# A change to a kernel

A Trainium2 kernel in raw Bass. Each change is traced through the code before it is run; then its result is given, and at the end why.

## The inputs

From the reference program:

~~~python
kernel_name = 'mk_xattn_ffn_d4_seqx_r8_f832e8'
~~~

The reference program's inputs, by name, type and shape:

~~~text
x: float32 [8, 256, 128]
ctx_768: float32 [8, 512, 96]
L0_xattn_Wq: float32 [128, 128]
L0_xattn_bq: float32 [128]
L0_xattn_Wk: float32 [96, 128]
L0_xattn_bk: float32 [128]
L0_xattn_Wv: float32 [96, 128]
L0_xattn_bv: float32 [128]
L0_xattn_Wo: float32 [128, 128]
L0_xattn_bo: float32 [128]
L0_xattn_ln_gamma: float32 [128]
L0_xattn_ln_beta: float32 [128]
L0_ffn_ln_g: float32 [128]
L0_ffn_ln_b: float32 [128]
L0_ffn_rW: float32 [128, 8]
L0_ffn_rb: float32 [8]
L0_ffn_W1: float32 [8, 128, 256]
L0_ffn_b1: float32 [8, 256]
L0_ffn_W2: float32 [8, 256, 128]
L0_ffn_b2: float32 [8, 128]
L1_xattn_W_d2v: float32 [128, 96]
L1_xattn_b_d2v: float32 [128]
L1_xattn_W_img: float32 [128, 128]
L1_xattn_b_img: float32 [128]
L1_xattn_W_txt: float32 [128, 128]
L1_xattn_b_txt: float32 [128]
L1_xattn_W_att0: float32 [64, 128]
L1_xattn_b_att0: float32 [64]
L1_xattn_W_att1: float32 [64, 128]
L1_xattn_b_att1: float32 [64]
L1_xattn_W_f1: float32 [512, 256]
L1_xattn_b_f1: float32 [512]
L1_xattn_W_f2: float32 [128, 512]
L1_xattn_b_f2: float32 [128]
L1_ffn_ln_g: float32 [128]
L1_ffn_ln_b: float32 [128]
L1_ffn_attn_w: float32 [128, 128]
L1_ffn_attn_b: float32 [128]
L1_ffn_gate_w: float32 [128, 8]
L1_ffn_w1: float32 [8, 128, 512]
L1_ffn_b1: float32 [8, 512]
L1_ffn_w2: float32 [8, 512, 128]
L1_ffn_b2: float32 [8, 128]
L1_ffn_next_w: float32 [128, 128]
L1_ffn_next_b: float32 [128]
L2_xattn_Wq: float32 [128, 512]
L2_xattn_Wk: float32 [96, 512]
L2_xattn_Wv: float32 [96, 512]
L2_xattn_Wo: float32 [512, 128]
L2_xattn_bo: float32 [128]
L2_ffn_W_Q: float32 [128, 128]
L2_ffn_W_K: float32 [128, 128]
L2_ffn_W_O: float32 [128, 128]
L2_ffn_W_inv: float32 [128, 128]
L2_ffn_V_fwd: float32 [8, 128, 64]
L2_ffn_W_fwd: float32 [8, 128, 64]
L2_ffn_U_fwd: float32 [8, 128, 64]
L2_ffn_b_fwd: float32 [8, 128]
L2_ffn_V_inv: float32 [8, 128, 64]
L2_ffn_W_inv_exp: float32 [8, 128, 64]
L2_ffn_U_inv: float32 [8, 128, 64]
L2_ffn_b_inv: float32 [8, 128]
L2_ffn_router_w1: float32 [128, 128]
L2_ffn_router_b1: float32 [128]
L2_ffn_router_w2: float32 [8, 128]
L2_ffn_router_b2: float32 [8]
L2_ffn_alpha_bi: float32 []
L2_ffn_expert_bias: float32 [8]
L3_xattn_Wq: float32 [128, 1024]
L3_xattn_Wk: float32 [96, 1024]
L3_xattn_Wv: float32 [96, 1024]
L3_xattn_Wo: float32 [1024, 128]
L3_xattn_bo: float32 [128]
L3_ffn_Wr: float32 [128, 8]
L3_ffn_br: float32 [8]
L3_ffn_W1: float32 [8, 128, 128]
L3_ffn_b1: float32 [8, 128]
L3_ffn_W2: float32 [8, 128, 128]
L3_ffn_b2: float32 [8, 128]
~~~

## The kernel

This version passes the check below. Parts that the changes do not touch are left out, as marked.

~~~python
from collections import namedtuple
from contextlib import ExitStack
import concourse.bass as bass
import numpy as np
from concourse import mybir
F32 = mybir.dt.float32
F32R = mybir.dt.float32r
BF16 = mybir.dt.bfloat16
I32 = mybir.dt.int32
ALU = mybir.AluOpType
ACT = mybir.ActivationFunctionType
AX = mybir.AxisListType
P = 128
B, T, D = 8, 256, 128
S, DC = 512, 96
N = B * T
TILES = N // P
TPB = T // P
KT = S // P
# ... lines 20 to 42 left out
    def __init__(self, engine, sem, per_turn=0):
        self.engine, self.sem, self.per_turn = engine, sem, per_turn
# ... lines 45 to 54 left out
class Scope:
# ... lines 56 to 59 left out
    def sb(self, name, shape, dtype=F32):
        return self.ctx.enter_context(self.nc.sbuf_tensor(f"{self.name}_{name}", shape, dtype))
    def ps(self, name, shape=(P, 512), dtype=F32):
        return self.ctx.enter_context(self.nc.psum_tensor(f"{self.name}_{name}_ps", list(shape), dtype))
# ... lines 64 to 82 left out
    for first, end in runs:
        e.sem_clear(range(first, end))
def wait(e, sem, count):
    if not isinstance(count, int) or count > 0:
        e.wait_ge(sem, count)
# ... lines 88 to 96 left out
def bcast(ap, shape):
    return ap.to_broadcast(shape)
# ... lines 99 to 237 left out
def l0_attention(nc, g, a):
    HEADS, HD = 16, 8
    GROUPS, GH = 4, 4
    STEPS = GROUPS * KT
    STACK = 4 * D
    with ExitStack() as ctx:
# ... lines 244 to 257 left out
        ident = s.sb("ident", [P, P], F32R)
        own_slot = s.sb("own_slot", [P, 2])
        eps = s.sb("eps", [P, TPB])
        zT = s.sb("zT", [P, T])
# ... lines 262 to 271 left out
        k_rows = s.sb("k_rows", [P, KT, D])
# ... lines 273 to 288 left out
        sc = [s.ps(f"scores{i}", (P, 2 * 512)) for i in range(2)]
# ... lines 290 to 482 left out
        def _(e):
# ... lines 484 to 587 left out
            def scores(b, n):
# ... lines 589 to 593 left out
                for half in range(2):
                    rows = slice(64 * half, 64 * half + 64)
# ... lines 596 to 598 left out
            def weighted(b, n):
# ... lines 600 to 607 left out
                for j in range(GH):
                    last = e.matmul(pvps[grp % 2][32 * j:32 * j + 32, 0:T], v[:, t, GH * grp + j, :],
                                    prob[n % 4][:, j * T:(j + 1) * T], start=t == 0, stop=t == KT - 1,
                                    tile_position=(0, 32 * j))
# ... lines 612 to 776 left out
        def _(e):
# ... lines 778 to 831 left out
            def context_top(b):
                e.tensor_reduce(g.ctx_tops[:, b:b + 1], g.ctxT[0:DC, b * S:(b + 1) * S], AX.X, ALU.max,
                                apply_absolute_value=True).then_inc(m.ctx_measured, 1)
# ... lines 835 to 879 left out
            def keep_qS(b, i, w):
                e.wait_ge(m.q_turned, 2 * b + i + 1)
                wait(e, m.scores_ready, STEPS * (b - 1) + 8 * i + 8)
                turned = work[w][:, :].bitcast(F32R).rearrange("p (g q) -> p g q", q=T)
# ... lines 884 to 1015 left out
class FirstChunk:
    TILES = 4
# ... lines 1018 to 1028 left out
        self.zT = s.sb("zT", [P, CT * P])
        self.z_hi, self.z_lo = s.sb("z_hi0", [P, CT * P], F32R), s.sb("z_lo0", [P, CT * P], F32R)
        self.logits = s.sb("logits", [P, CT, E])
        self.top = s.sb("red0", [P, CT])
# ... lines 1033 to 1042 left out
        self.zT = s.sb("zT", [P, N])
        self.top = s.sb("top", [P, 2 * B])
        self.img_top = s.sb("img_top", [P, B])
        self.avg = s.sb("avg", [P, B])
def l0_ffn(nc, g, a):
    HF = 256
    FT = HF // P
# ... lines 1050 to 1066 left out
    with ExitStack() as ctx:
        s = Scope(nc, ctx, "l0f")
        first = g.l0_first
# ... lines 1070 to 1074 left out
        zT = first.zT
# ... lines 1076 to 1175 left out
        def _(e):
# ... lines 1177 to 1260 left out
            def turn_l2(name, first, count):
                chain_free(name)
                for i, (_, src) in enumerate(g.to_turn[first:first + count]):
                    rows, cols = src.shape
# ... lines 1265 to 1270 left out
            def spread(name, i):
# ... lines 1272 to 1366 left out
        def _(e):
# ... lines 1368 to 1404 left out
            def keep_l2(name, first, count):
                e.wait_ge(m.chain_filled, filled(name))
                for i, (to, src) in enumerate(g.to_turn[first:first + count]):
                    rows, cols = src.shape
# ... lines 1409 to 1502 left out
        def _(e):
# ... lines 1504 to 1611 left out
            def largest(name, i):
                e.wait_ge(m.chain_filled, filled(name))
                e.tensor_reduce(one_top[:, i:i + 1], chain[0:1, 0:P], AX.X, ALU.max).then_inc(m.top_found, 1)
                e.wait_ge(m.top_found, i + 1)
                e.tensor_scalar(one_step[:, i:i + 1], one_top[:, i:i + 1], 1e-8, 1.0 / 127.0, ALU.max, ALU.mult
                                ).then_inc(m.step_ready, 1)
# ... lines 1618 to 1627 left out
            def sum_weights():
# ... lines 1629 to 1685 left out
            def top_of_rows(c):
                e.wait_ge(m.next_z_ready, CT * (c + 1))
                e.tensor_reduce(l1.top[:, B + c:B + c + 1], next_z[:, :, :].rearrange("p t d -> p (t d)"), AX.X, ALU.max,
                                apply_absolute_value=True).then_inc(m.next_top_ready, 1)
# ... lines 1690 to 1792 left out
        self.scores_ready = s.sem(f"{name}_scores_ready")
# ... lines 1794 to 1797 left out
        self.turned = s.sem(f"{name}_turned")
# ... lines 1799 to 1857 left out
class LastExperts:
    K = 2
    EARLY = B - 1
    def __init__(self, s, g, a):
        K = self.K
        self.g, self.a = g, a
        self.early = Choice(s, g, "early", self.EARLY, K)
        self.final = Choice(s, g, "final", 1, K)
# ... lines 1866 to 1876 left out
        at = (b % 2 * self.K + k) * D
# ... lines 1878 to 1881 left out
        choice, at = (self.early, b) if b < self.EARLY else (self.final, 0)
        first, second = self.a["L3_ffn_W1"], self.a["L3_ffn_W2"]
# ... lines 1884 to 1924 left out
    def scalar_second_bias(self, e, src, first, count, turn):
        e.wait_ge(self.m.b2_chosen, turn)
        e.activation(self.b2[:, first:first + count, :], src[:, 0:count * D].rearrange("p (b d) -> p b d", d=D), ACT.Copy,
                     scale=1.0 / self.K).then_inc(self.m.b2_kept, 1)
    def scalar_hidden(self, e, b, src):
# ... lines 1930 to 1933 left out
        for k in range(self.K):
            e.activation(self.h[b % 2][:, k, :], src[:, k * T:(k + 1) * T], ACT.Gelu,
                         bias=self.b1[:, k, b:b + 1]).then_inc(self.m.h_kept, 1)
# ... lines 1937 to 1946 left out
def wide_attention(nc, g, name, HEADS, wq, wk, wv, wo, bo, last_tiles, last_tokens, a=None):
    HD = 64
    SCALE = HD ** -0.5
    C = HEADS // 2
    UNITS = 4
# ... lines 1952 to 1954 left out
    with ExitStack() as scope:
# ... lines 1956 to 1969 left out
        pT = [s.sb(f"probT{i}", [P, KT, 2, T]) for i in range(2)]
# ... lines 1971 to 1974 left out
        sps = s.ps("scores", (P, UNITS * 512))
# ... lines 1976 to 2002 left out
        def late_rows():
            rows = tps[0][:, 0:len(last_tiles) * P]
# ... lines 2005 to 2070 left out
        def _(e):
# ... lines 2072 to 2087 left out
            def project_v(b, c, side, out=None):
                out = work[1] if out is None else out
                half = slice(c // KT * 512, (c // KT + 1) * 512)
# ... lines 2091 to 2096 left out
            def scores(b, c, halves=range(TPB)):
# ... lines 2098 to 2100 left out
                for i in halves:
# ... lines 2102 to 2109 left out
                    for k, (q, key) in enumerate(((q_hi, k_hi), (q_hi, k_lo), (q_lo, k_hi))):
                        for h in range(2):
                            rows = slice(HD * h, HD * h + HD)
# ... lines 2113 to 2115 left out
            def turned(b, c, u, out):
# ... lines 2117 to 2411 left out
        def _(e):
# ... lines 2413 to 2425 left out
            def invert(b, c, i):
                at = slot(c, 2 * i)
                e.wait_ge(m.exp_ready, UNITS * (C * b + c) + 2 * i + 2)
                e.reciprocal(rinv[:, at:at + 2], rsum[:, at:at + 2]).then_inc(m.rinv_ready, 1)
            def keep_turned(b, c, u, src):
                n = C * b + c
                e.wait_ge(m.turned, UNITS * n + u + 1)
                wait(e, m.o_ready, n - 1)
                e.tensor_copy(pT[c % 2][:, :, u % 2, u // 2 * P:u // 2 * P + P],
                              src[:, :].rearrange("p (t q) -> p t q", q=P)).then_inc(m.pT_kept_dve, 1)
            def keep_o(b, c):
                e.wait_ge(m.o_ready, C * b + c + 1)
                e.tensor_copy(oT[:, c, :], work[0][:, 0:T]).then_inc(m.o_kept, 1)
# ... lines 2439 to 2547 left out
def l1_ffn(nc, g, a):
    FF = 512
    FT = FF // P
    MB = TILES // E
    PAIR = 2
    NT = PAIR * MB
    TURNS = E // PAIR
    W = MB * P
# ... lines 2556 to 2559 left out
    HALF = B // 2
    BATCHES = [u + HALF * m for u in range(TURNS) for m in range(MB)]
    with ExitStack() as ctx:
# ... lines 2563 to 2567 left out
        sc = s.sb("out_scale", [P, 1])
# ... lines 2569 to 2575 left out
        zT = s.sb("zT", [P, NT * P])
# ... lines 2577 to 2583 left out
        weights = SplitWeights(s, g, a, ("2q", "2k", "2v"))
        ahead = Ahead(s, g, NT)
        turn_ps, mix_ps = s.ps("turned"), s.ps("mixed")
        hps = [s.ps(f"h{i}") for i in range(HBANKS)]
        yps = [s.ps(f"y{i}") for i in range(PAIR)]
        ops = s.ps("o")
# ... lines 2590 to 2645 left out
        def _(e):
# ... lines 2647 to 2666 left out
            def mix(u):
# ... lines 2668 to 2675 left out
                e.matmul(mix_ps[:, :], g.l1_attn_w[:, :], zT[:, :], start=False, stop=True).then_inc(m.xa_ready, 1)
# ... lines 2677 to 2695 left out
            def next_layer(u):
# ... lines 2697 to 2700 left out
                last.then_inc(m.o_ready, 1)
# ... lines 2702 to 2739 left out
        def _(e):
            def shift(i):
                hb, xb = batch_of(i)
                e.activation(hb, hb, ACT.Identity, scale=inverse[:, HID:HID + 1], bias=g.magic[:, :]).then_inc(m.shifted, 1)
# ... lines 2744 to 2748 left out
            def keep_xa(u):
                e.wait_ge(m.xa_ready, u + 1)
                wait(e, m.h_ready, HB * (u - 1))
                e.activation(xaT[u % 2][:, :], mix_ps[:, :], ACT.Identity, bias=g.l1_attn_b[:, 0:1]).then_inc(m.xaT_ready, 1)
            def gelus(u, j):
                for f in range(FT):
# ... lines 2755 to 2758 left out
                    e.activation(h[:, j, f, :], hps[at % HBANKS][:, (n % 2) * W:(n % 2 + 1) * W], ACT.Gelu,
                                 bias=g.l1_b1[:, (PAIR * u + j) * FT + f:(PAIR * u + j) * FT + f + 1]).then_inc(m.h_kept, 1)
# ... lines 2761 to 2786 left out
        def _(e):
# ... lines 2788 to 2823 left out
            def keep_y(u, j):
                e.wait_ge(m.y_ready, PAIR * u + j + 1)
                wait(e, m.o_ready, u)
                b2 = PAIR * u + j
                e.tensor_scalar(yT[:, j * W:(j + 1) * W], yps[j][:, 0:W], g.l1_b2[:, b2:b2 + 1], None, ALU.add).then_inc(m.yT_ready, 1)
            def add_bias(u):
                e.wait_ge(m.o_ready, u + 1)
                wait(e, m.x_updated, PAIR * u)
                e.tensor_tensor(og[:, :, :], ops[:, :].rearrange("p (i d) -> p i d", d=D),
                                bcast(g.l1_next_b[:, :].unsqueeze(1), [P, NT, D]), ALU.add).then_inc(m.biased_ready, 1)
# ... lines 2834 to 2840 left out
            e.tensor_tensor(sc[:, :], step[:, HID:HID + 1], wscale[:, f2:f2 + 1], ALU.mult).then_inc(m.scale_ready, 1)
# ... lines 2842 to 2886 left out
            e.wait_ge(weights.w_lo_ready, len(weights.names))
def l2_ffn(nc, g, a):
    C = 4
    CT = 4
    W = CT * P
    TURNS = TILES // CT
    ROWS = 64
    with ExitStack() as outer:
# ... lines 2895 to 2906 left out
        with ExitStack() as ctx:
# ... lines 2908 to 2910 left out
            ident = s.sb("ident", [P, P], F32R)
            zero = s.sb("zero", [P, D])
            PARTS = [(0, TILES - CT), (TILES - CT, TILES)]
            scale = s.sb("scale", [P, 2, TILES])
            red = [s.sb(f"red{k}", [P, 2, TILES]) for k in range(4)]
            bias = s.sb("bias", [P, E])
# ... lines 2917 to 2923 left out
            weights = SplitWeights(s, g, a, ("3q", "3k", "3v"))
# ... lines 2925 to 2949 left out
            def _(e):
# ... lines 2951 to 2955 left out
                e.tensor_copy(w_st[:, :, ROWS:P], bcast(zero[:, 0:1].unsqueeze(2), [P, TILES, P - ROWS])).then_inc(m.zeroed, 1)
# ... lines 2957 to 2975 left out
                e.wait_ge(weights.w_lo_ready, len(weights.names))
            @block.tensor
            def _(e):
# ... lines 2979 to 2998 left out
                for step in range(1, TURNS + 3):
# ... lines 3000 to 3004 left out
                    if 0 <= c < TURNS:
                        chunk = g.zT[:, c * W:(c + 1) * W]
# ... lines 3007 to 3036 left out
            def _(e):
                for step in range(1, TURNS + 2):
# ... lines 3039 to 3045 left out
                    if 0 <= c < TURNS:
                        e.wait_ge(m.iq_ready, c + 1)
                        e.activation(qT[1][:, c * W:(c + 1) * W], ring[place[c, "iq"]][:, :], ACT.Copy).then_inc(m.iq_kept, 1)
                        for r in range(2):
# ... lines 3050 to 3052 left out
                            e.activation(hT[r][c % 2][:, :], ring[place[c, f"h{r}"]][:, :], ACT.Gelu,
                                         bias=g.l2_rb1[:, 0:1]).then_inc(m.h_kept, 1)
# ... lines 3055 to 3061 left out
            def _(e):
# ... lines 3063 to 3068 left out
                e.tensor_copy(ident[:, :], g.ident).then_inc(m.ident_ready, 1)
# ... lines 3070 to 3097 left out
                def shift(n):
# ... lines 3099 to 3104 left out
                    e.tensor_tensor(shifted[:, :, lo:hi, :], biased[:, :, lo:hi, :],
                                    bcast(red[0][:, :, lo:hi].unsqueeze(3), shape(n)), ALU.subtract).then_inc(m.shifted_ready, 1)
# ... lines 3107 to 3133 left out
        with ExitStack() as ctx:
# ... lines 3135 to 3148 left out
            ops = s.ps("out")
            ups = s.ps("update")
# ... lines 3151 to 3194 left out
            def _(e):
                def products(u, n):
# ... lines 3197 to 3201 left out
                    pair = slice(c * P, (c + 1) * P)
# ... lines 3203 to 3219 left out
                def out(u, n):
# ... lines 3221 to 3223 left out
                    at = slice(c * P, (c + 1) * P)
                    if n == 0:
                        e.matmul(ops[:, :], b_parts[:, :], wT[:, u * W:(u + 1) * W], start=True, stop=False)
                    e.wait_ge(m.prod_hi_ready, STEPS * u + n + 1)
                    e.matmul(ops[:, :], u_hi[r][:, at], prod_hi[n % 2], start=False, stop=False)
                    e.matmul(ops[:, :], u_lo[r][:, at], prod_hi[n % 2], start=False, stop=False)
# ... lines 3230 to 3236 left out
                    last = e.matmul(ops[:, :], u_hi[r][:, at], prod_lo[n % 2][:, :], start=False, stop=n == STEPS - 1)
# ... lines 3238 to 3273 left out
            def _(e):
# ... lines 3275 to 3282 left out
                def keep_o(u):
                    e.wait_ge(m.prod_used, STEPS * (u + 1))
                    if u < TURNS - 1:
                        e.activation(oT[:, :], ops[:, :], ACT.Copy).then_inc(m.oT_kept, 1)
                    else:
                        for half in (slice(0, W // 2), slice(W // 2, W)):
                            e.activation(oT[:, half], ops[:, half], ACT.Copy).then_inc(m.oT_kept, 1)
# ... lines 3290 to 3371 left out
QW = ["d2v", "img", "txt", "att0", "att1", "f1", "f2"]
def l1_attention(nc, g, a):
    FT = 4
    INV_SQRT = 1.0 / np.sqrt(D)
    with ExitStack() as outer:
        so = Scope(nc, outer, "l1a")
        l1 = g.l1
        q, wscale, step, inverse, top = l1.q, l1.wscale, l1.step, l1.inverse, l1.top
        CTX, VIS, IMG, Z, FUSED, HID = range(6)
        img, avg, zT = l1.img, l1.avg, l1.zT
# ... lines 3382 to 3384 left out
        with ExitStack() as ctx:
# ... lines 3386 to 3388 left out
            ORDER = [(0, 0), (1, 0), (2, 0), (3, 0), (0, 1)]
            for b in range(4, B):
                ORDER += [(b, 0), (b - 3, 1)]
            ORDER += [(b, 1) for b in range(B - 3, B)]
            AT = {which: n for n, which in enumerate(ORDER)}
            KEPT_K, KEPT_ROWS = 2, 4
            ENDS = (0, STEPS - 1)
# ... lines 3396 to 3404 stand in the diff
            shift_z = s.sb("shifted_z", [P, 2 * T])
# ... lines 3406 to 3412 stand in the diff
            rinv = s.sb("rinv", [P, 4 * TPB])
            prob = [[s.sb(f"prob{i}{k}", [P, S]) for k in range(TPB)] for i in range(2)]
            pT = [s.sb(f"probT{i}", [P, KT, T]) for i in range(2)]
            kT_ps, kr_ps, f_ps, ops = s.ps("kT"), s.ps("k_rows"), s.ps("f"), s.ps("o")
# ... lines 3417 to 3430 stand in the diff
            @block.vector
            def _(e):
                def quantise_i(b):
                    if b == 0:
                        e.wait_ge(m.first_shifted, 1)
                    else:
                        e.wait_ge(m.i_shifted, b)
                    e.tensor_scalar(qi[:, b * S:(b + 1) * S], shift_i[b % 2][:, :], MAGIC, None, ALU.subtract
                                    ).then_inc(m.quantised_i, 1)
                def quantise_z(u):
                    if u == 0:
                        e.wait_ge(m.first_shifted_z, 1)
                    else:
                        e.wait_ge(m.z_shifted, u)
                    e.tensor_scalar(qz[:, u * 2 * T:(u + 1) * 2 * T], shift_z[:, :], MAGIC, None, ALU.subtract
# ... lines 3446 to 3463 stand in the diff
                    e.tensor_reduce(rmax[:, column(n, k)], sps[k][:, :], AX.X, ALU.max, negate=True).then_inc(m.max_ready, 1)
                def invert(n, k):
                    e.wait_ge(m.exp_ready, TPB * n + k + 1)
                    e.reciprocal(rinv[:, column(n, k)], rsum[:, column(n, k)]).then_inc(m.rinv_ready, 1)
                    if n in ENDS:
                        p = prob[n % 2][k]
                        e.wait_ge(m.rinv_ready, TPB * n + k + 1)
# ... lines 3471 to 3493 stand in the diff
                    if n == -1:
                        quantise_z(1)
                    if n + 1 < STEPS:
# ... lines 3497 to 3505 stand in the diff
                    for u in range(2, B // 2):
                        if AT[2 * u, 0] - 4 == n:
                            quantise_z(u)
                    if n + 1 < STEPS:
# ... lines 3510 to 3516 stand in the diff
                quantise_i(0)
                e.scalar_tensor_tensor(out=kT_sc[:, 0:1], in0=step[:, IMG:IMG + 1], scalar=INV_SQRT, in1=w("att0"),
                                       op0=ALU.mult, op1=ALU.mult).then_inc(m.scales_ready, 1)
                e.scalar_tensor_tensor(out=kT_sc[:, 1:2], in0=step[:, IMG:IMG + 1], scalar=INV_SQRT, in1=w("att1"),
                                       op0=ALU.mult, op1=ALU.mult).then_inc(m.scales_ready, 1)
                for r in range(R):
                    e.tensor_scalar(kT_bias[:, r:r + 1], g.l1_batt[r][:, 0:1], INV_SQRT, None, ALU.mult).then_inc(m.scales_ready, 1)
                e.tensor_tensor(sc[:, 2:3], step[:, Z:Z + 1], w("txt"), ALU.mult).then_inc(m.scales_ready, 1)
# ... lines 3525 to 3535 stand in the diff
                    if n == 0:
# ... lines 3537 to 3544 stand in the diff
                def shift_image(b):
                    wait(e, m.quantised_i, b - 1)
                    e.tensor_scalar(shift_i[b % 2][:, :], img[:, b * S:(b + 1) * S], inverse[:, IMG:IMG + 1], MAGIC,
                                    ALU.mult, ALU.add).then_inc(m.i_shifted, 1)
                def shift_text(u):
                    e.wait_ge(m.quantised_z, u)
                    e.tensor_scalar(shift_z[:, :], zT[:, u * 2 * T:(u + 1) * 2 * T], inverse[:, Z:Z + 1], MAGIC,
                                    ALU.mult, ALU.add).then_inc(m.z_shifted, 1)
                def divide(n, k):
                    p = prob[n % 2][k]
                    e.wait_ge(m.rinv_ready, TPB * n + k + 1)
                    e.tensor_tensor(p[:, :], p[:, :], bcast(rinv[:, column(n, k)], [P, S]), ALU.mult).then_inc(m.prob_ready, 1)
                def slot(n):
                    if n + 1 < STEPS and n + 1 not in ENDS:
                        divide(n + 1, 0)
                        divide(n + 1, 1)
                    for b in range(3, B):
                        if AT[b, 0] - 4 == n:
                            shift_image(b)
# ... lines 3564 to 3576 stand in the diff
            def _(e):
                def keep_k(n):
                    r = ORDER[n][1]
                    e.wait_ge(m.kT_projected, n + 1)
# ... lines 3581 to 3595 stand in the diff
                    wait(e, m.turned, TPB * (n - 2) + k + 1)
                    e.activation(prob[n % 2][k][:, :], sps[k][:, :], ACT.Exp, bias=rmax[:, column(n, k)],
                                 accum_out=rsum[:, column(n, k)]).then_inc(m.exp_ready, 1)
                def keep_turned(n, k):
                    e.wait_ge(m.turned, TPB * n + k + 1)
                    wait(e, m.o_ready, n - 1)
                    e.activation(pT[n % 2][:, :, k * P:(k + 1) * P], tps[k][:, :].rearrange("p (t q) -> p t q", q=P),
                                 ACT.Copy).then_inc(m.pT_kept, 1)
                def slot(n):
                    if n + 2 < STEPS:
                        keep_k(n + 2)
                    if n == 0:
                        keep_sum(1)
# ... lines 3609 to 3619 stand in the diff
                e.activation(shift_i[0][:, :], img[:, 0:S], ACT.Identity, scale=inverse[:, IMG:IMG + 1],
                             bias=g.magic[:, :]).then_inc(m.first_shifted, 1)
                e.wait_ge(m.scales_ready, 7)
                keep_k(0)
# ... lines 3624 to 3629 stand in the diff
                def project(n):
                    b, r = ORDER[n]
                    e.wait_ge(m.quantised_i, b + 1)
                    wait(e, m.kT_kept, n)
                    e.matmul(kT_ps[:, :], q[weights[r]][:, :], qi[:, b * S:(b + 1) * S], start=True, stop=True
                             ).then_inc(m.kT_projected, 1)
# ... lines 3636 to 3654 stand in the diff
                    if r == 0:
                        e.wait_ge(m.sum_kept, b // 2 + 1)
                    else:
# ... lines 3658 to 3665 stand in the diff
                        e.wait_ge(m.end_divided, TPB * ENDS.index(n) + k + 1)
                    else:
                        e.wait_ge(m.prob_ready, TPB * (n - 1) + k + 1)
                    wait(e, m.pT_kept, TPB * (n - 1) + k + 1)
                    for t in range(KT):
                        last = e.transpose(tps[k][:, t * P:(t + 1) * P], prob[n % 2][k][:, t * P:(t + 1) * P], g.ident)
                    last.then_inc(m.turned, 1)
# ... lines 3673 to 3709 stand in the diff
            CHUNKS = N // S
            BANKS = 6
            PER = S // T
            part = s.sb("part", [P, 2])
            one_top = s.sb("one_top", [1, 2])
            one_step = s.sb("one_step", [1, 2])
            sc = s.sb("out_scale", [P, 1])
# ... lines 3717 to 3722 left out
            m = s.sems(["part_ready", "turned", "top_found", "step_ready", "spread", "scale_ready", "out_scale_ready", "avg_shifted",
                        "avg_quantised", "shifted", "quantised", "h_ready", "h_kept", "top_ready", "x_biased"])
            block = s.block()
            @block.gpsimd
            def _(e):
                for u in range(TILES // 4):
                    e.wait_ge(m.quantised, CHUNKS)
                    xs = g.x[:, 4 * u:4 * u + 4, :]
                    e.tensor_tensor(xs, xs, bcast(g.l1_bf2[:, :].unsqueeze(1), [P, 4, D]), ALU.add).then_inc(m.x_biased, 1)
                e.wait_ge(m.x_biased, TILES // 4)
            @block.scalar
            def _(e):
                def shifted(c):
                    e.activation(shift[c][:, :], zT[:, c * S:(c + 1) * S], ACT.Identity, scale=inverse[:, FUSED:FUSED + 1],
                                 bias=g.magic[:, :]).then_inc(m.shifted, 1)
                def keep_h(c, k):
                    e.wait_ge(m.h_ready, FT * c + k + 1)
                    e.activation(hid[:, k, c * S:(c + 1) * S], hps[(FT * c + k) % BANKS][:, :], ACT.Relu, scale=sc[:, :],
                                 bias=g.l1_bf1[:, k:k + 1]).then_inc(m.h_kept, 1)
                e.wait_ge(m.scale_ready, 2)
                shifted(0)
                e.activation(shift_a[:, :], avg[:, :], ACT.Identity, scale=inverse[:, FUSED:FUSED + 1], bias=g.magic[:, :]).then_inc(m.avg_shifted, 1)
# ... lines 3745 to 3751 left out
            def _(e):
                def largest_part(i, src):
                    e.tensor_reduce(part[:, i:i + 1], src, AX.X, ALU.max).then_inc(m.part_ready, 1)
                def largest(i):
                    e.wait_ge(m.turned, i + 1)
                    e.tensor_reduce(one_top[:, i:i + 1], chain[0:1, 0:P], AX.X, ALU.max).then_inc(m.top_found, 1)
                    e.wait_ge(m.top_found, i + 1)
                    e.tensor_scalar(one_step[:, i:i + 1], one_top[:, i:i + 1], 1e-8, 1.0 / 127.0, ALU.max, ALU.mult
                                    ).then_inc(m.step_ready, 1)
                def keep_scale(i, at):
                    e.wait_ge(m.spread, i + 1)
                    e.reciprocal(inverse[:, at:at + 1], chain[:, 0:1]).then_inc(m.scale_ready, 1)
# ... lines 3764 to 3768 left out
                def largest_h(c, k):
                    n = FT * c + k
                    e.wait_ge(m.h_kept, n + 1)
                    e.tensor_reduce(top[:, n:n + 1], hid[:, k, c * S:(c + 1) * S], AX.X, ALU.max).then_inc(m.top_ready, 1)
                largest_part(0, top[:, 0:B + 1])
                largest(0)
                keep_scale(0, FUSED)
                e.tensor_tensor(sc[:, :], step[:, FUSED:FUSED + 1], w("f1"), ALU.mult).then_inc(m.out_scale_ready, 1)
# ... lines 3777 to 3784 left out
                e.wait_ge(m.top_ready, CHUNKS * FT)
                largest_part(1, top[:, 0:CHUNKS * FT])
                largest(1)
                keep_scale(1, HID)
            @block.tensor
            def _(e):
                def turn_part(i):
                    e.wait_ge(m.part_ready, i + 1)
                    wait(e, m.scale_ready, 2 * i)
                    e.transpose(chain[0:1, 0:P], part[:, i:i + 1], g.ident).then_inc(m.turned, 1)
                def spread(i):
                    e.wait_ge(m.step_ready, i + 1)
                    e.matmul(chain[:, 0:1], g.ones[0:1, 0:P], one_step[:, i:i + 1], start=True, stop=True).then_inc(m.spread, 1)
                def hidden(c, k):
                    n = FT * c + k
                    wait(e, m.h_kept, n - BANKS + 1)
                    features = slice(k * P, (k + 1) * P)
# ... lines 3802 to 3804 left out
                    e.matmul(out, q["f1"][:, 1, features], bcast(qa[:, PER * c:PER * (c + 1)].unsqueeze(2), [P, PER, T]),
# ... lines 3806 to 3808 left out
                spread(0)
# ... lines 3810 to 3817 left out
                spread(1)
# ... lines 3819 to 3822 left out
def build(nc, a, stages=None):
    with ExitStack() as ctx, ExitStack() as for_l3, ExitStack() as for_l2, ExitStack() as for_arena, ExitStack() as for_l0, ExitStack() as for_turning, ExitStack() as for_l1, ExitStack() as for_wide, ExitStack() as for_zT:
# ... lines 3825 to 3827 left out
        def keep(name, shape, dtype=F32):
            return life[-1].enter_context(nc.sbuf_tensor(name, shape, dtype))
        def loaded(name, shape, src, where=None):
            t = keep("w_" + name, shape)
            (g.loads if where is None else where).append((t[tuple(slice(None) for _ in shape)], src))
# ... lines 3833 to 3842 left out
        g.ident = g.const[:, C_ID:C_ID + P]
# ... lines 3844 to 3850 left out
        def row(v):
            return a[v].unsqueeze(0)
        def rows(v):
            return a[v].unsqueeze(0).to_broadcast([P, a[v].shape[0]])
# ... lines 3855 to 3861 left out
        def transposed(name, w):
            rows, cols = a[w].shape
            t = keep("w_" + name, [cols, rows])
            raws.append((name, [rows, cols], a[w], [(t[:, :], lambda raw: raw[:, :])]))
            return t
        def biased(name, w, bias, width):
            t = keep("w_" + name, [DC + 1, width])
            g.loads_first.append((t[0:DC, :], a[w]))
            if bias is not None:
                g.loads_first.append((t[DC:DC + 1, :], row(bias)))
# ... lines 3872 to 3879 left out
        g.l1_next_b = loaded("l1_next_b", [P, D], rows("L1_ffn_next_b"))
        g.l1_bd2v = columns((row("L1_xattn_b_d2v"), 0))
        g.l1_bimg = columns((row("L1_xattn_b_img"), 0))
        g.l1_btxt = columns((row("L1_xattn_b_txt"), 0))
        g.l1_btxt_swapped = columns((row("L1_xattn_b_txt")[:, D // 2:D], 0), (row("L1_xattn_b_txt")[:, 0:D // 2], D // 2))
        g.l1_batt = [columns((row(f"L1_xattn_b_att{i}"), 0), (row(f"L1_xattn_b_att{i}"), D // 2)) for i in range(2)]
        g.l1_batt_rows = []
        for i in range(2):
            t = keep(f"w_l1_batt_rows{i}", [P, D])
            for half in range(2):
                g.loads.append((t[:, half * D // 2:(half + 1) * D // 2], rows(f"L1_xattn_b_att{i}")))
            g.l1_batt_rows.append(t)
        g.l1_bf1 = columns((a["L1_xattn_b_f1"].rearrange("(f p) -> f p", p=P), 0))
        g.l1_bf2 = loaded("l1_bf2", [P, D], rows("L1_xattn_b_f2"))
        def wide_weights(l, heads):
            w = heads * 64
            wo = loaded(f"l{l}_wo", [P, heads // 2, D], a[f"L{l}_xattn_Wo"].rearrange("(c p) d -> p c d", p=P))
            bo = loaded(f"l{l}_bo", [P, D], rows(f"L{l}_xattn_bo"))
# ... lines 3898 to 3913 left out
        g.l2_rb2 = loaded("l2_rb2", [P, E], rows("L2_ffn_router_b2"))
# ... lines 3915 to 3961 left out
        def shared_by_wide_layers(life):
            def take(name, shape, dtype):
                return life.enter_context(nc.sbuf_tensor(name, shape, dtype))
# ... lines 3965 to 3970 left out
        for stage in STAGES:
            if stage is l1_ffn:
                shared_by_wide_layers(for_wide)
            if stage in (l2_attention, l3_attention):
                for_zT.close()
                g.zT = for_zT.enter_context(nc.sbuf_tensor("zT_of_" + stage.__name__, [P, N], F32))
# ... lines 3977 to 4002 left out
~~~

## The check

Each version is built for the chip and then run in the instruction-level simulator with its race detector on. The run must end, and the outputs must be finite and agree with the reference within bounds. A version can fail by a data race, a semaphore race, a deadlock, NaN or inf, wrong values, a read of memory that it has not written, or a refusal by the build. The simulator fills memory that was never written with NaN and refuses most reads of bytes that still belong to an earlier tile.

## Change 1, to the kernel above

~~~diff
--- before.py
+++ after.py
@@ -3396,9 +3396,12 @@
             SUM_AT = {u: max(0, AT[2 * u, 0] - 3) for u in range(1, B // 2)}
             HALF, SUMS = D // 2, 3
             sc = s.sb("out_scales", [P, 3])
-            q_sum = s.sb("q_text_sum", [D, D], BF16)
+            o_sc = s.sb("o_scale", [P, 1])
+            q_sum = s.sb("q_text_sum", [D, HALF], BF16)
+            spread = [s.sb(f"spread{k}", [P, P]) for k in range(TPB)]
+            o_sum = s.sb("o_sums", [P, B, P])
             b_sum = s.sb("text_sum_bias", [P, 1])
-            zS = s.sb("z_sum", [P, SUMS * 2 * T])
+            zS = s.sb("z_sum", [P, SUMS, 2, P])
             kT_sc = s.sb("kT_scales", [P, R])
             kT_bias = s.sb("kT_biases", [P, R])
             shift_i = [s.sb(f"shifted_img{i}", [P, S]) for i in range(2)]
@@ -3406,7 +3409,7 @@
             qi = s.sb("q_img", [P, B * S], BF16)
             qz = s.sb("q_z", [P, N], BF16)
             kT = [s.sb(f"kT{i}", [P, S]) for i in range(KEPT_K)]
-            kt = [s.sb(f"k_rows{i}", [P, KT, D]) for i in range(KEPT_ROWS)]
+            kt = [s.sb(f"k_rows{i}", [P, KT, HALF]) for i in range(KEPT_ROWS)]
             unread = s.sb("unread", [P, 1])
             rmax = s.sb("rmax", [P, 4 * TPB])
             rsum = s.sb("rsum", [P, 4 * TPB])
@@ -3417,14 +3420,16 @@
             sps = [s.ps(f"scores{i}") for i in range(TPB)]
             tps = [s.ps(f"turned{i}") for i in range(TPB)]
             m = s.sems(["scales_ready", "first_shifted", "first_shifted_z", "i_shifted", "z_shifted", "quantised_i", "quantised_z", "kT_projected",
-                        "kT_kept", "kr_projected", "kr_kept", "f_projected", "f0_ready", "sum_weights", "sum_projected", "sum_kept", "sum_updated", "scores_ready", "max_ready",
-                        "exp_ready", "rinv_ready", "prob_ready", "turned", "pT_kept", "o_ready", "f_updated", "top_ready",
+                        "kT_kept", "kr_projected", "kr_kept", "f_projected", "f_kept", "o_scaled", "sum_weights", "sum_projected", "sum_kept", "sum_updated", "scores_ready", "max_ready",
+                        "exp_ready", "rinv_ready", "prob_ready", "turned", "pT_kept", "o_ready", "o_kept", "top_ready",
                         "avg_scaled", "end_divided", "table_loaded"])
             block = s.block()
-            def sum_at(b):
-                return (b // 2 % SUMS * 2 + b % 2) * T
             def sums(u):
-                return zS[:, sum_at(2 * u):sum_at(2 * u) + 2 * T]
+                return zS[:, u % SUMS, :, :]
+            def sum_of(b):
+                return zS[:, b // 2 % SUMS, b % 2, :]
+            def final_slot(b):
+                return AT[b, 1] + 2
             def column(n, k):
                 c = TPB * (n % 4) + k
                 return slice(c, c + 1)
@@ -3446,18 +3451,15 @@
                                     ).then_inc(m.quantised_z, 1)
                 def keep_sum_first():
                     e.wait_ge(m.sum_projected, 1)
-                    e.wait_ge(m.sum_weights, 3)
-                    e.tensor_scalar(sums(0), f_ps[:, :], sc[:, 2:3], b_sum[:, 0:1], ALU.mult, ALU.add).then_inc(m.sum_kept, 1)
-                def keep_f(u):
-                    e.wait_ge(m.f_projected, u + 1)
-                    e.tensor_scalar(zT[:, u * 2 * T:(u + 1) * 2 * T], f_ps[:, :], sc[:, 2:3], g.l1_btxt[:, 0:1], ALU.mult, ALU.add
-                                    ).then_inc(m.f0_ready, 1)
+                    e.wait_ge(m.sum_weights, 2)
+                    e.tensor_scalar(sums(0), f_ps[:, 0:T].rearrange("p (b q) -> p b q", q=P), sc[:, 2:3], b_sum[:, 0:1], ALU.mult, ALU.add
+                                    ).then_inc(m.sum_kept, 1)
                 def keep_rows(n):
                     r = ORDER[n][1]
                     e.wait_ge(m.kr_projected, n + 1)
                     wait(e, m.o_ready, n - KEPT_ROWS + 1)
-                    e.scalar_tensor_tensor(out=kt[n % KEPT_ROWS][:, :, :], in0=kr_ps[:, :].rearrange("p (t d) -> p t d", d=D),
-                                           scalar=sc[:, r:r + 1], in1=bcast(g.l1_batt_rows[r][:, :].unsqueeze(1), [P, KT, D]),
+                    e.scalar_tensor_tensor(out=kt[n % KEPT_ROWS][:, :, :], in0=kr_ps[:, 0:KT * HALF].rearrange("p (t d) -> p t d", d=HALF),
+                                           scalar=sc[:, r:r + 1], in1=bcast(g.l1_batt_rows[r][:, 0:HALF].unsqueeze(1), [P, KT, HALF]),
                                            op0=ALU.mult, op1=ALU.add).then_inc(m.kr_kept, 1)
                 def maximum(n, k):
                     e.wait_ge(m.scores_ready, TPB * n + k + 1)
@@ -3471,23 +3473,24 @@
                         e.tensor_scalar(p[:, :], p[:, :], rinv[:, column(n, k)], None, ALU.mult).then_inc(m.end_divided, 1)
                 def update(n):
                     b, r = ORDER[n]
-                    z = zT[:, b * T:(b + 1) * T]
                     e.wait_ge(m.o_ready, n + 1)
                     if r == 0:
-                        half = zS[:, sum_at(b):sum_at(b) + T]
                         e.wait_ge(m.sum_kept, b // 2 + 1)
-                        e.scalar_tensor_tensor(out=half, in0=ops[:, 0:T], scalar=0.2, in1=half, op0=ALU.mult, op1=ALU.add
+                        e.scalar_tensor_tensor(out=sum_of(b), in0=ops[:, 0:P], scalar=0.2, in1=sum_of(b), op0=ALU.mult, op1=ALU.add
                                                ).then_inc(m.sum_updated, 1)
-                        e.wait_ge(m.f0_ready, b // 2 + 1)
-                    e.scalar_tensor_tensor(out=z, in0=ops[:, 0:T], scalar=0.1, in1=z, op0=ALU.mult, op1=ALU.add
-                                           ).then_inc(m.f_updated, 1)
-                def largest(n):
-                    b, r = ORDER[n]
-                    if r == 1:
-                        e.wait_ge(m.f_updated, n + 1)
-                        e.tensor_reduce(top[:, b:b + 1], zT[:, b * T:(b + 1) * T], AX.X, ALU.max,
-                                        apply_absolute_value=True).then_inc(m.top_ready, 1)
+                        e.tensor_scalar(o_sum[:, b, :], ops[:, 0:P], o_sc[:, 0:1], None, ALU.mult).then_inc(m.o_kept, 1)
+                    else:
+                        e.wait_ge(m.o_kept, AT[b, 0] + 1)
+                        e.scalar_tensor_tensor(out=o_sum[:, b, :], in0=ops[:, 0:P], scalar=o_sc[:, 0:1], in1=o_sum[:, b, :],
+                                               op0=ALU.mult, op1=ALU.add).then_inc(m.o_kept, 1)
+                def largest(b):
+                    e.wait_ge(m.f_kept, b + 1)
+                    e.tensor_reduce(top[:, b:b + 1], zT[:, b * T:(b + 1) * T], AX.X, ALU.max,
+                                    apply_absolute_value=True).then_inc(m.top_ready, 1)
                 def slot(n):
+                    for b in range(B):
+                        if final_slot(b) + 1 == n:
+                            largest(b)
                     if n + 1 < STEPS:
                         maximum(n + 1, 0)
                         maximum(n + 1, 1)
@@ -3497,9 +3500,6 @@
                         invert(n + 1, 0)
                     if n + 2 < STEPS:
                         keep_rows(n + 2)
-                    for u in range(1, B // 2):
-                        if SUM_AT[u] + 1 == n:
-                            keep_f(u)
                     for b in range(3, B):
                         if AT[b, 0] - 3 == n:
                             quantise_i(b)
@@ -3510,7 +3510,6 @@
                         invert(n + 1, 1)
                     if n >= 1:
                         update(n - 1)
-                        largest(n - 1)
                 e.tensor_scalar(shift_z[:, :], zT[:, 0:2 * T], inverse[:, Z:Z + 1], MAGIC, ALU.mult, ALU.add
                                 ).then_inc(m.first_shifted_z, 1)
                 quantise_z(0)
@@ -3525,11 +3524,15 @@
                 e.tensor_tensor(sc[:, 0:1], step[:, IMG:IMG + 1], w("att0"), ALU.mult).then_inc(m.scales_ready, 1)
                 e.tensor_tensor(sc[:, 1:2], step[:, IMG:IMG + 1], w("att1"), ALU.mult).then_inc(m.scales_ready, 1)
                 e.wait_ge(m.scales_ready, 7)
+                e.reciprocal(o_sc[:, :], sc[:, 2:3]).then_inc(m.o_scaled, 1)
                 keep_sum_first()
                 keep_rows(0)
                 quantise_i(1)
                 quantise_i(2)
                 slot(-1)
+                e.wait_ge(m.o_scaled, 1)
+                e.tensor_scalar(o_sc[:, :], o_sc[:, :], 0.1, None, ALU.mult).then_inc(m.o_scaled, 1)
+                e.wait_ge(m.o_scaled, 2)
                 e.tensor_scalar(avg[:, :], avg[:, :], 1.0 / S, None, ALU.mult).then_inc(m.avg_scaled, 1)
                 for n in range(STEPS):
                     slot(n)
@@ -3537,8 +3540,13 @@
                         e.wait_ge(m.avg_scaled, 1)
                         e.tensor_reduce(top[:, B:B + 1], avg[:, :], AX.X, ALU.max, apply_absolute_value=True
                                         ).then_inc(m.top_ready, 1)
+                for b in range(B):
+                    if final_slot(b) == STEPS - 1:
+                        largest(b)
                 update(STEPS - 1)
-                largest(STEPS - 1)
+                for b in range(B):
+                    if final_slot(b) >= STEPS:
+                        largest(b)
             @block.gpsimd
             def _(e):
                 clear_ended(e)
@@ -3564,13 +3572,21 @@
                     for u in range(2, B // 2):
                         if AT[2 * u, 0] - 5 == n:
                             shift_text(u)
-                for half in (slice(0, HALF), slice(HALF, D)):
-                    e.tensor_tensor(q_sum[:, half], q["txt"][:, 0:HALF], q["txt"][:, HALF:D], ALU.add).then_inc(m.sum_weights, 1)
+                e.tensor_tensor(q_sum[:, :], q["txt"][:, 0:HALF], q["txt"][:, HALF:D], ALU.add).then_inc(m.sum_weights, 1)
                 e.tensor_tensor(b_sum[:, :], g.l1_btxt[:, :], g.l1_btxt_swapped[:, :], ALU.add).then_inc(m.sum_weights, 1)
                 e.wait_ge(m.scales_ready, 7)
                 shift_image(1)
                 shift_image(2)
                 shift_text(1)
+                for k in range(TPB):
+                    e.memset(spread[k][:, :], 0.0).then_inc(m.sum_weights, 1)
+                e.wait_ge(m.sum_weights, 4)
+                for k in range(TPB):
+                    rows = slice(HALF * k, HALF * k + HALF)
+                    for half in (slice(0, HALF), slice(HALF, D)):
+                        e.tensor_tensor(spread[k][rows, half], g.ident[rows, 0:HALF], g.ident[rows, HALF:D], ALU.add
+                                        ).then_inc(m.sum_weights, 1)
+                e.wait_ge(m.sum_weights, 8)
                 for n in range(-1, STEPS):
                     slot(n)
             @block.scalar
@@ -3581,15 +3597,15 @@
                     wait(e, m.scores_ready, TPB * (n - KEPT_K + 1))
                     e.activation(kT[n % KEPT_K][:, :], kT_ps[:, :], ACT.Identity, scale=kT_sc[:, r:r + 1],
                                  bias=kT_bias[:, r:r + 1]).then_inc(m.kT_kept, 1)
-                def keep_f_first():
-                    e.wait_ge(m.f_projected, 1)
-                    e.activation(zT[:, 0:2 * T], f_ps[:, :], ACT.Identity, scale=sc[:, 2:3],
-                                 bias=g.l1_btxt[:, 0:1]).then_inc(m.f0_ready, 1)
+                def keep_final(b):
+                    e.wait_ge(m.f_projected, b + 1)
+                    e.activation(zT[:, b * T:(b + 1) * T], f_ps[:, 0:T], ACT.Identity, scale=sc[:, 2:3],
+                                 bias=g.l1_btxt[:, 0:1]).then_inc(m.f_kept, 1)
                 def keep_sum(u):
                     e.wait_ge(m.sum_projected, u + 1)
                     if u >= SUMS:
                         e.wait_ge(m.scores_ready, TPB * (AT[2 * (u - SUMS) + 1, 1] + 1))
-                    e.activation(sums(u), f_ps[:, :], ACT.Identity, scale=sc[:, 2:3],
+                    e.activation(sums(u), f_ps[:, 0:T].rearrange("p (b q) -> p b q", q=P), ACT.Identity, scale=sc[:, 2:3],
                                  bias=b_sum[:, 0:1]).then_inc(m.sum_kept, 1)
                 def exps(n, k):
                     e.wait_ge(m.max_ready, TPB * n + k + 1)
@@ -3609,11 +3625,12 @@
                     if n + 1 < STEPS:
                         exps(n + 1, 0)
                         exps(n + 1, 1)
-                    if n == -1:
-                        keep_f_first()
                     for u in range(2, B // 2):
                         if SUM_AT[u] == n:
                             keep_sum(u)
+                    for b in range(B):
+                        if final_slot(b) == n:
+                            keep_final(b)
                     if n >= 0:
                         keep_turned(n, 0)
                         keep_turned(n, 1)
@@ -3624,6 +3641,9 @@
                 e.activation(unread[:, :], g.neg_half[:, 0:1], ACT.Exp).then_inc(m.table_loaded, 1)
                 for n in range(-1, STEPS):
                     slot(n)
+                for b in range(B):
+                    if final_slot(b) >= STEPS:
+                        keep_final(b)
             @block.tensor
             def _(e):
                 weights = ("att0", "att1")
@@ -3636,19 +3656,30 @@
                     wait(e, m.kr_kept, n)
                     for t in range(KT):
                         chunk = b * S + t * P
-                        last = e.matmul(kr_ps[:, t * P:(t + 1) * P], qi[:, chunk:chunk + P], q[weights[r]][:, :],
+                        last = e.matmul(kr_ps[:, t * HALF:(t + 1) * HALF], qi[:, chunk:chunk + P], q[weights[r]][:, 0:HALF],
                                         start=True, stop=True)
                     last.then_inc(m.kr_projected, 1)
-                def project_sum(u):
+                def f_bank_free(sums, finals):
+                    wait(e, m.sum_kept, sums)
+                    wait(e, m.f_kept, finals)
+                def project_sum(u, finals):
                     e.wait_ge(m.quantised_z, u + 1)
-                    e.wait_ge(m.sum_weights, 3)
-                    wait(e, m.f0_ready, u)
-                    e.matmul(f_ps[:, :], q_sum[:, :], qz[:, u * 2 * T:(u + 1) * 2 * T], start=True, stop=True
-                             ).then_inc(m.sum_projected, 1)
-                def project_f(u):
-                    e.wait_ge(m.sum_kept, u + 1)
-                    e.matmul(f_ps[:, :], q["txt"][:, :], qz[:, u * 2 * T:(u + 1) * 2 * T], start=True, stop=True
-                             ).then_inc(m.f_projected, 1)
+                    e.wait_ge(m.sum_weights, 2)
+                    f_bank_free(u, finals)
+                    both = qz[:, u * 2 * T:(u + 1) * 2 * T].rearrange("p (b k q) -> p b k q", k=TPB, q=P)
+                    for k in range(TPB):
+                        last = e.matmul(f_ps[HALF * k:HALF * k + HALF, 0:T], q_sum[:, :], both[:, :, k, :], start=True, stop=True,
+                                        tile_position=(0, HALF * k))
+                    last.then_inc(m.sum_projected, 1)
+                def final(b, sums):
+                    e.wait_ge(m.sum_weights, 8)
+                    f_bank_free(sums, b)
+                    e.wait_ge(m.o_kept, AT[b, 1] + 1)
+                    for k in range(TPB):
+                        out = f_ps[:, k * P:(k + 1) * P]
+                        e.matmul(out, q["txt"][:, :], qz[:, b * T + k * P:b * T + (k + 1) * P], start=True, stop=False)
+                        last = e.matmul(out, spread[k][:, :], o_sum[:, b, :], start=False, stop=True)
+                    last.then_inc(m.f_projected, 1)
                 def scores(n):
                     b, r = ORDER[n]
                     e.wait_ge(m.kT_kept, n + 1)
@@ -3658,8 +3689,8 @@
                         e.wait_ge(m.sum_updated, b + 1)
                     wait(e, m.exp_ready, TPB * n)
                     for k in range(TPB):
-                        first, rows = sum_at(b) + k * P, slice(HALF * k, HALF * k + HALF)
-                        e.matmul(sps[k][:, :], zS[rows, first:first + P], kT[n % KEPT_K][rows, :], start=True, stop=True,
+                        rows = slice(HALF * k, HALF * k + HALF)
+                        e.matmul(sps[k][:, :], sum_of(b)[rows, :], kT[n % KEPT_K][rows, :], start=True, stop=True,
                                  tile_position=(HALF * k, 0)).then_inc(m.scores_ready, 1)
                 def turned(n, k):
                     if n in ENDS:
@@ -3673,37 +3704,41 @@
                 def attended(n):
                     e.wait_ge(m.pT_kept, TPB * (n + 1))
                     e.wait_ge(m.kr_kept, n + 1)
-                    wait(e, m.f_updated, n)
+                    wait(e, m.o_kept, n)
                     for t in range(KT):
-                        last = e.matmul(ops[:, 0:T], kt[n % KEPT_ROWS][:, t, :], pT[n % 2][:, t, :], start=t == 0, stop=t == KT - 1)
+                        for k in range(TPB):
+                            last = e.matmul(ops[HALF * k:HALF * k + HALF, 0:P], kt[n % KEPT_ROWS][:, t, :],
+                                            pT[n % 2][:, t, k * P:(k + 1) * P], start=t == 0, stop=t == KT - 1,
+                                            tile_position=(0, HALF * k))
                     last.then_inc(m.o_ready, 1)
                 def slot(n):
                     if n == 0:
                         project(n + 2)
-                        project_sum(1)
+                        project_sum(1, 0)
                     if n + 1 < STEPS:
                         scores(n + 1)
                     if 0 != n < STEPS - 2:
                         project(n + 2)
-                    if n == -1:
-                        project_f(0)
-                    for u in range(1, B // 2):
-                        if u > 1 and SUM_AT[u] == n:
-                            project_sum(u)
-                        if SUM_AT[u] + 1 == n:
-                            project_f(u)
+                    for u in range(2, B // 2):
+                        if SUM_AT[u] == n:
+                            project_sum(u, sum(final_slot(b) < n for b in range(B)))
+                    for b in range(B):
+                        if final_slot(b) == n:
+                            final(b, 2 + sum(SUM_AT[u] <= n for u in range(2, B // 2)))
                     if n >= 0:
                         turned(n, 0)
                         turned(n, 1)
                     if n >= 1:
                         attended(n - 1)
                 keep_busy(e, g, tps[0], 6)
-                project_sum(0)
+                project_sum(0, 0)
                 project(0)
                 keep_busy(e, g, tps[0], 4)
                 for n in range(-1, STEPS):
                     slot(n)
+                final(B - 2, B // 2)
                 attended(STEPS - 1)
+                final(B - 1, B // 2)
                 keep_busy(e, g, tps[0], 4)
         with ExitStack() as ctx:
             s = Scope(nc, ctx, "l1a_f1")
~~~

### Trace

1. The hunks, in order.
- Allocations: new `o_sc` [P,1], `spread[0..1]` [P,P], `o_sum` [P,8,128]; `q_sum` [128,64] bf16; `zS` [P,3,2,128]; `kt` [P,4,64].
- Semaphores: `f0_ready`, `f_updated` go; `f_kept`, `o_scaled`, `o_kept` come. Helpers `sums`, `sum_of`, `final_slot`.
- Vector: `keep_sum_first` reads `f_ps[:, 0:T]`, `keep_f` goes, `keep_rows` uses 64 columns, `update` writes `o_sum`, `largest(b)` waits on `f_kept`, `o_sc` is formed.
- GpSimd: one `q_sum` add, memsets and adds into `spread`, all on `sum_weights`.
- Scalar: `keep_final(b)` writes `zT` from `f_ps`; `keep_sum` gets the new view.
- Tensor: narrower `kr_ps`, column-tiled `project_sum` and `attended`, new `final`, `scores` reads `sum_of(b)[rows, :]`.

2. Schedule. ORDER is (0,0)0, (1,0)1, (2,0)2, (3,0)3, (0,1)4, (4,0)5, (1,1)6, (5,0)7, (2,1)8, (6,0)9, (3,1)10, (7,0)11, (4,1)12, (5,1)13, (6,1)14, (7,1)15. STEPS is not printed; 16 entries give 16. `final_slot` for b=0..7: 6, 8, 10, 12, 14, 15, 16, 17. SUM_AT: u1 = 0, u2 = 2, u3 = 6. In-loop finals are b=0..5; the tail holds 6 and 7, matching `final(B - 2)` and `final(B - 1)`.

3. Layout. `project_sum` puts token half k on partitions 64k..64k+63, with columns (b, q); `sums(u)` is [P,2,128] and matches. `scores` takes `sum_of(b)[rows, :]`, 64 features by 128 tokens of half k. `attended` writes `ops[64k.., 0:P]` in the same form, so `update` adds like to like. The halves of `kt` were duplicates; `l1_batt_rows` loads one bias into both halves, and 64 columns carry the same data.

4. `spread` values. For k=0, rows 0..63: `ident[r, 0:64] + ident[r, 64:128]` = e_r + 0, written to both column halves. For k=1, rows 64..127: 0 + e_(r-64). So `spread[k].T @ o_sum[:, b, :]` copies half k to all 128 features. `o_sc` = 0.1/sc2, and `keep_final` multiplies by `sc[:, 2:3]`, giving sc2·f + 0.1(o0+o1) + bias, the old `zT`. The other 64 rows are the memset zeros times finite `o_sum`, all 128 partitions of which `update` writes. The values agree up to fp32 rounding.

5. `sum_weights` counts. All increments come from GpSimd: `q_sum` 1, `b_sum` 2, memsets 3 and 4, adds 5..8. Can `wait_ge(m.sum_weights, 2)` be met by a memset in place of `b_sum`? The memsets sit behind `e.wait_ge(m.scales_ready, 7)` and behind `shift_text(1)`, which waits `quantised_z` >= 1; none of these orders the completion of `b_sum`. The Trainium skill, "PSUM — Partial Sum Buffer", gives the GpSimd queue as strict FIFO, and each Q7 core works through its share in order, so an instruction completing on all eight cores cannot precede an earlier one. Value 2 names `b_sum`. The adds wait for 4 after the memsets, `final` waits for 8.

6. `o_sc`. The reciprocal follows `e.wait_ge(m.scales_ready, 7)`. Printed increments: 2 for `kT_sc`, R for `kT_bias` (R not printed, two weights give 2), `sc[:, 2:3]` fifth, then 6 and 7. Covered. The in-place multiply waits `o_scaled` 1, and the wait for 2 stands before the first `update` in slot 1.

7. `o_kept`. One increment per `update(n)`, in order, so it reaches n+1 after `update(n)`. For r=1, n=4: waits `AT[0,0] + 1` = 1, the writer of `o_sum[:, 0, :]`. For n=15: waits 12. `attended(n)` waits `o_kept` >= n before overwriting `ops`. For r=0 the `sum_updated` instruction also reads `ops`, ahead of the `o_kept` one on the same engine, the same two-read shape that `f_updated` closed; the later instruction's completion covers the earlier read on that in-order queue.

8. The `f_ps` bank in tensor order: sum0, sum1 (slot 0), sum2 (slot 2), sum3 (slot 6), final0 (slot 6), final1 (8), up to final7.
- sum1 waits `sum_kept` 1; sum2 waits 2, finals 0; sum3 waits 3, finals with slot < 6 = 0.
- final0: sums = 2 + 2 = 4, so `keep_sum(3)` has read; `f_kept` 0.
- final b waits `f_kept` >= b.
Each write follows the last reader, and each reader waits on `sum_projected` or `f_projected`. `sum_kept` value 1 comes from vector, 2 from scalar; `keep_sum(1)` depends on sum1, which waits for 1, so the order is fixed.

9. Deadlock in slot 6. Tensor: `scores(7)`, `project(8)`, sum3, final0. `keep_sum(3)` waits `scores_ready` >= 2·(AT[1,1]+1) = 14, given by `scores(6)` in slot 5. Scalar runs `keep_k(8)`, `exps(7, ·)`, `keep_sum(3)`, `keep_final(0)`, then `keep_turned(6)`; tensor issues `turned(6)` after final0. final0 needs `o_kept` 5, from `update(4)` at the end of vector slot 5, fed by `attended(4)` in tensor slot 5. `largest(0)` opens vector slot 7 and needs only scalar slot 6. Tail: final6 needs `o_kept` 15, from vector slot 15; vector then runs `largest(5)`, `update(15)`, `largest(6)`, `largest(7)`; `largest(4)` opened slot 15. final7 needs `o_kept` 16 and `f_kept` 7, both reachable. No cycle.

10. `zS` slot reuse: u=3 lands in slot 0. Last reader is `scores(6)`, count 14; that matmul waited `sum_updated` 2, so the vector updates are also behind it.

11. Removed waits. `zT` batch b is now written by scalar while GpSimd `shift_text(u)` reads it. final b reads `qz` with no `quantised_z` wait, but `project_sum(b // 2)` waited for it earlier on the tensor queue; all four sums precede final0. `quantised_z` 4 implies `z_shifted` 3, so every read of old `zT` precedes `keep_final(0)`. `top_ready` still totals 8 + 1, and the last `largest` waits `f_kept` 8.

12. PSUM groups. In `attended`, k=0 writes quadrants 0-1 and k=1 quadrants 2-3, so each `start` clears only its own bits; these are column tiles, which may share a bank. `tile_position=(0, 64k)` matches the output start. In `final`, group k=0 closes before k=1 starts; the clear drops bits, not data. Each group has a bf16 matmul (`qz`) and then an fp32 one (`spread`, `o_sum`), both fp32 out. The Trainium skill describes accumulation per output element and names no input-type condition; whether the builder checks this is not printed. Each matmul's own operands agree in type, and the second adds where the first set the bits.

13. Operands. GpSimd touches SBUF only; rows 64..127 start alike for inputs and output. Vector instructions take one PSUM input. The moving `both[:, :, k, :]` is [128,2,128], 256 columns into a [64,256] output. Space per partition: +1024 +4096 +4, against −128, −3072 (`zS`), −4096 (`kt`): a net fall.

14. Weighing. No certain fault was found. What remains possible: the builder objecting to the strided moving operand or the mixed-type group, or rounding at the later quantisation. The riskiest new access is `final` overwriting `f_ps` and reading `o_sum`, closed by `f_bank_free(sums, b)` and `e.wait_ge(m.o_kept, AT[b, 1] + 1)`. The forecast is a pass.

Verdict before the run: it passes the check (chance of passing: 77 in 100).

### Result

The version passed the check. It also gave the right result on a Trainium2 chip.

## Why change 1 passed

A near version failed with a data race:

~~~text
RaceCondition: Serialization hazard (Pool instruction with Q7 core 0 reading SBUF partitions 64-79 then Pool instruction with Q7 core 4 reading SBUF partitions 64-79): the earlier instruction is Pool instruction #192 and engine Pool is only synchronized with Pool instructions through #188 when the current instruction issues; two Q7 cores both reading, or both writing, the same 16 SBUF partitions at the same time can corrupt data and hang the Pool engine (seen on trn2 hardware). Make the Pool engine wait for the earlier instruction's completion before it issues the current one.
Earlier instruction:
[cut]
~~~

From that version to this one:

~~~diff
--- before.py
+++ after.py
@@ -3587,4 +3587,5 @@
                         e.tensor_tensor(spread[k][rows, half], g.ident[rows, 0:HALF], g.ident[rows, HALF:D], ALU.add
                                         ).then_inc(m.sum_weights, 1)
+                e.wait_ge(m.sum_weights, 8)
                 for n in range(-1, STEPS):
                     slot(n)
~~~

The tightest place was the GpSimd queue, right after the new `spread` adds. For k=1 these run on `rows` 64..127. The message and the settled chip behaviour count Q7 cores from the operand's start partition, so core 0 reads partitions 64-79. The next Pool compute instruction, `shift_image(3)` in slot -1 (`AT[3, 0] - 4` = -1), starts at partition 0, so core 4 reads 64-79.

The rule comes from the message: two cores both reading, or both writing, the same 16 partitions can corrupt data and hang Pool, even on different tensors. The Trainium skill's "GPSIMD Engine Reference" states that consecutive Pool instructions are no barrier between cores.

The GpSimd `e.wait_ge(m.sum_weights, 8)` closes it: 1 + 1 + 2 + 4 = 8 increments, so all four adds complete before any `slot(n)`. The near version lacked that line. Its pair is likely the last k=1 add and `shift_image(3)`: #188 to #192 spans four instructions, which fits sync through the memsets (count 4) with the four adds open. The memsets are closed by the wait for 4; the k=0 and k=1 adds touch disjoint partitions.

The trace in hindsight. The trace missed the closest risk. Step 5 counted `sum_weights` to 8 correctly but credited that count only to `final`; the GpSimd wait for 8 before `slot(n)` was never examined. Step 13 checked the rows 64..127 adds only for matching starts, not against neighbouring Pool instructions. Steps 8, 9 and 11 carried the forecast and hold. Steps 2 and 6 inferred STEPS and R from left-out lines. The passes in the simulator and on the chip settle the doubts over the mixed-type group in `final`, the strided `both[:, :, k, :]` and rounding.

To carry over. When a change adds a GpSimd instruction whose operands start at a non-zero partition, check the Pool instructions before and after it.
